# A change to a kernel

A Trainium2 kernel in Tile for eight cores. Each change is traced through the code before it is run; then its result is given, and at the end why.

## The inputs

From the reference program:

~~~python
kernel_name = 'mk_prb_d1_jaxref_r8_3da866'
~~~

The reference program's inputs, by name, type and shape, before any split over the cores:

~~~text
L0_attn_x: bfloat16 [16, 256, 128]
L0_attn_in_proj_w: bfloat16 [4, 384, 128]
L0_attn_in_proj_b: bfloat16 [4, 384]
L0_attn_out_proj_w: bfloat16 [4, 128, 128]
L0_attn_out_proj_b: bfloat16 [4, 128]
L0_attn_ffn1_w: bfloat16 [4, 512, 128]
L0_attn_ffn1_b: bfloat16 [4, 512]
L0_attn_ffn2_w: bfloat16 [4, 128, 512]
L0_attn_ffn2_b: bfloat16 [4, 128]
L0_attn_ln1_w: bfloat16 [4, 128]
L0_attn_ln1_b: bfloat16 [4, 128]
L0_attn_ln2_w: bfloat16 [4, 128]
L0_attn_ln2_b: bfloat16 [4, 128]
L0_attn_final_w: bfloat16 [128]
L0_attn_final_b: bfloat16 [128]
L0_ffn_router_prob: bfloat16 [4, 256, 4]
L0_ffn_norm_w: bfloat16 [128]
L0_ffn_norm_b: bfloat16 [128]
L0_ffn_q_w: bfloat16 [128, 128]
L0_ffn_q_b: bfloat16 [128]
L0_ffn_k_w: bfloat16 [128, 128]
L0_ffn_k_b: bfloat16 [128]
L0_ffn_v_w: bfloat16 [128, 128]
L0_ffn_v_b: bfloat16 [128]
L0_ffn_o_w: bfloat16 [128, 128]
L0_ffn_o_b: bfloat16 [128]
~~~

## The kernel

This version passes the check below. Lines that stand in the diff are not repeated here, as marked.

~~~python
import numpy as np
import ml_dtypes
from concourse import bass, mybir
from concourse.mybir import ActivationFunctionType as AF
from concourse.mybir import AluOpType as ALU
BF = mybir.dt.bfloat16
F32 = mybir.dt.float32
AX = mybir.AxisListType.X
L, D, H, T, NB = 4, 128, 16, 256, 2
EPS = 1e-5
BIG = 1.0e30
def input_shard_spec():
    return {"L0_attn_x": (("core_a", "core_b", "hbm"), None, None)}
def _bf(a):
    return np.asarray(a, np.float32).astype(ml_dtypes.bfloat16)
def _constants():
    c = {}
    p = np.arange(128)
    c["ident"] = np.eye(128)
    km = np.zeros((128, 4))
    for j in range(4):
        km[(p // 8) % 4 == j, j] = 1.0
    c["km4"] = km
    ms = np.zeros((128, 6, 128))
    sr = np.zeros((128, 4, 256))
    lc = np.zeros((128, 4, 256))
    lcf = np.zeros((128, 2, 128))
    k = np.arange(256)
    n = np.arange(128)
    mlt = np.zeros((128, 4, 128))
    idr = np.zeros((128, 4, 32))
    onx = np.zeros((128, 4, 32))
    onf = np.zeros((128, 2, 32))
    for g in range(4):
        ms[32 * g:32 * g + 3] = 1.0
        for l in range(28):
            sr[32 * g + 3 + l, :, (k % 128) % 28 == l] = 1.0
            for cc in range(5):
                ms[32 * g + 3 + l, cc] = np.where(n < 28 * cc + l, -BIG, 0.0)
        for j in range(4):
            slope = np.float64(2.0 ** (-0.5 * (4 * g + j + 1)))
            v = (np.float32(slope) * k).astype(np.float64)
            hi = _bf(v).astype(np.float64)
            mid = _bf(v - hi).astype(np.float64)
            lo = _bf(v - hi - mid).astype(np.float64)
            for r, part in enumerate((hi, mid, lo)):
                sr[32 * g + r, j] = part
                lc[32 * g + 4 + r, j] = part
            lc[32 * g + j, j] = 1.0
        for j in range(2):
            lcf[32 * g + j, j] = 1.0
    for l in range(32):
        idr[p % 32 == l, :, l] = 1.0
        for cc in range(4):
            mlt[p % 32 == l, cc, :] = np.where(n > 32 * cc + l, -BIG, 0.0)
    for j in range(4):
        onx[:, j, 8 * j:8 * j + 8] = 1.0
    for j in range(2):
        onf[:, j, 16 * j:16 * j + 16] = 1.0
    c.update(ms=ms, sr=sr, lc=lc, mlt=mlt, idr=idr, onx=onx, onf=onf, lcf=lcf)
    out, off = {}, 0
    parts = []
    for n, a in c.items():
        a2 = a.reshape(128, -1)
        out[n] = (off, a.shape[1:])
        off += a2.shape[1]
        parts.append(_bf(a2))
    return np.ascontiguousarray(np.concatenate(parts, 1)), out
def kernel(tc, ins, outs):
    nc = tc.nc
    I = {k[3:]: v[tuple(slice(None) for _ in v.shape)] for k, v in ins.items()}
    out = outs[0][:, :, :]
    V, S, G, P, SY = nc.vector, nc.scalar, nc.gpsimd, nc.tensor, nc.sync
    carr, cofs = _constants()
# ... lines 75 to 82 stand in the diff
    with ExitStack() as es:
        con = es.enter_context(tc.sbuf_pool(name="con", bufs=1))
        wk = es.enter_context(tc.sbuf_pool(name="wk", bufs=2))
        sm = es.enter_context(tc.sbuf_pool(name="sm", bufs=3))
        pb = es.enter_context(tc.sbuf_pool(name="pb", bufs=1))
        ps = es.enter_context(tc.psum_pool(name="ps", bufs=6))
        pm = es.enter_context(tc.psum_pool(name="pm", bufs=1))
        def ttile(dt=F32):
            return ps.tile([128, 512 if dt == F32 else 1024], dt, tag="t", name="t")
        def mis(b, dt=F32):
            return pm.tile([128, 512 if dt == F32 else 1024], dt, tag=f"mis{b}", name="mis")
        xin = con.tile([128, 4, 128], BF, name="xin")
        ct = con.tile([128, carr.shape[1]], BF, name="ct")
        vrow = con.tile([128, 128], BF, name="vrow")
        wnat = [con.tile([128, 12, 128], BF, name=f"wnat{l}") for l in range(L)]
        wfn = con.tile([128, 4, 128], BF, name="wfn")
        ct32 = con.tile([128, 130], F32, name="ct32")
        bc = con.tile([128, 12, 128], BF, name="bc")
        nA = cofs["ms"][0]
        V.memset(vrow[:], 0.0)
        rows, n = {}, 0
        vec = []
        for nm, ap in (
            ("ln1w", I["attn_ln1_w"]), ("ln1b", I["attn_ln1_b"]),
# ... lines 107 to 121 stand in the diff
            if part == 0:
                eng.dma_start(out=w[:, 0:3, :], in_=I["attn_in_proj_w"][l].rearrange("(c o) d -> o c d", o=128))
            elif part == 1:
                eng.dma_start(out=w[:, 3, :], in_=I["attn_out_proj_w"][l])
            elif part == 2:
                eng.dma_start(out=w[:, 4:8, :], in_=I["attn_ffn1_w"][l].rearrange("(c o) d -> o c d", o=128))
            else:
# ... lines 129 to 134 stand in the diff
        vload(S, 2)
        for i in range(3, 9):
            vload(G, i)
# ... lines 138 to 144 stand in the diff
            wload(SY, 0, part)
        for i, nm in ((8, "ffn_v_b"), (9, "ffn_o_b"), (10, "attn_final_w"), (11, "attn_final_b")):
            G.dma_start(out=bc[:, i, :], in_=I[nm].rearrange("(o d) -> o d", o=1).broadcast_to([128, 128]))
        G.dma_start(out=bc[:, 0:4, :], in_=I["attn_out_proj_b"].unsqueeze(0).broadcast_to([128, 4, 128]))
        G.dma_start(out=bc[:, 4:8, :], in_=I["attn_ffn2_b"].unsqueeze(0).broadcast_to([128, 4, 128]))
        for l in range(1, L):
            for part in range(4):
                wload(SY, l, part)
        def C(n):
            o, shp = cofs[n]
            v = ct[:, o:o + int(np.prod(shp))]
            if len(shp) == 2:
# ... lines 157 to 164 stand in the diff
        vaf = [con.tile([128, 4, 64], BF, name=f"vaf{i}") for i in range(4)]
        xfT = con.tile([128, 2, 256], F32, name="xfT")
        oTf = [con.tile([128, 256], BF, name=f"oTf{b}") for b in range(NB)]
        for i in range(4):
            V.memset(m4[i][:], 0.0)
            V.memset(m4[i][:].rearrange("p (g c) -> p g c", g=4)[:, :, 4:7], 1.0)
            V.memset(va[i][:], 0.0)
        for i in range(4):
            V.memset(m4f[i][:], 0.0)
            V.memset(vaf[i][:], 0.0)
        V.memset(xfT[:], 0.0)
        for b in range(NB):
            V.memset(oTf[b][:], 0.0)
        kmask = con.tile([128, 4, 256], BF, name="kmask")
        G.tensor_copy(kmask[:], C("km4").unsqueeze(2).broadcast_to([128, 4, 256]))
        def diag(t, nj, w):
            a = t[:]
            return bass.AP(a.tensor, a.offset, [a.ap[0], [32 * nj, 4], [32 + w, nj], [1, w]])
        vcol = con.tile([128, 128], F32, name="vcol")
        def col(nm, i=0):
# ... lines 185 to 196 stand in the diff
            t = con.tile([128, 12, 128], BF, name=f"wT{l}")
            wT[l] = t
            tv = t[:].rearrange("p a b -> p (a b)")
            pt = ttile(BF)
            for c in range(3):
                P.transpose(pt[:, c * 128:(c + 1) * 128], wnat[l][:, c, :], ident)
            S.copy(tv[:, 0:384], pt[:, 0:384])
        def prep_rest(l):
            t = wT[l]
            tv = t[:].rearrange("p a b -> p (a b)")
            pt = ttile(BF)
            for c in range(3, 8):
                P.transpose(pt[:, (c - 3) * 128:(c - 2) * 128], wnat[l][:, c, :], ident)
            V.tensor_copy(tv[:, 384:1024], pt[:, 0:640])
            pt = ttile(BF)
            for c in range(8, 12):
                P.transpose(pt[:, (c - 8) * 128:(c - 7) * 128], wnat[l][:, c, :], ident)
            S.copy(tv[:, 1024:1536], pt[:, 0:512])
            bvb = wk.tile([128, 128], BF, tag="bvb", name="bvb")
            G.tensor_copy(bvb[:], col("bi", 3 * l + 2).broadcast_to([128, 128]))
            pt = ttile()
            P.matmul(pt[:, 0:128], bvb[:], t[:, 3, :], start=True, stop=True)
            V.tensor_tensor(bcx[:, l, :], pt[:, 0:128], bc[:, l, :], ALU.add)
        def stats(src, b):
            st = sm.tile([128, 2, 6], F32, tag=f"st{b}", name="st")
            mv = sm.tile([128, 2, 2], F32, tag=f"mv{b}", name="mv")
            rs = sm.tile([128, 2], F32, tag=f"rs{b}", name="rs")
            for i in range(2):
# ... lines 225 to 246 stand in the diff
        def input_norm(b):
            xi = xin[:, 2 * b:2 * b + 2, :]
            mv, rs = stats(xi, b)
            for i in range(2):
# ... lines 251 to 260 stand in the diff
            P.matmul(pq[:, 0:256], W[:, 0, :], xT[:], start=True, stop=True)
# ... lines 262 to 349 stand in the diff
                    ph = ttile()
# ... lines 351 to 374 stand in the diff
            for i in range(2):
                V.tensor_scalar(xnf[b][:, i, :], x[b][:, i, :], mv[:, i, 0:1], rs[:, i:i + 1], ALU.subtract, ALU.mult)
            G.tensor_tensor(base[b][:], x[b][:], xin[:, 2 * b:2 * b + 2, :], ALU.add)
            G.tensor_tensor(base[b][:], base[b][:], bc[:, 11, :].unsqueeze(1).broadcast_to([128, 2, 128]), ALU.add)
            for e in range(4):
                m = 128 >> e
                pp = slice(64 * (e % 2), 64 * (e % 2) + 64)
                G.tensor_tensor(base[b][pp, e // 2, 0:m], base[b][pp, e // 2, 0:m], bc[pp, 9, 0:m], ALU.add)
        def f_branch(b):
            t0 = 256 * b
            lcf = C("lcf")
            px = ttile()
            for i in range(2):
                P.transpose(px[:, i * 128:(i + 1) * 128], xnf[b][:, i, :], ct32[:, 0:128])
            for e in range(4):
# ... lines 390 to 441 stand in the diff
                for lhs, c0 in (("v", 0), ("s", 256)):
                    for kb in range(2):
                        for g, r in enumerate(RGS):
# ... lines 445 to 451 stand in the diff
                V.tensor_tensor(oTf[b][0:m, ts_], po[0:m, ts_], rc[0:m, ts_], ALU.mult)
            yield 2.0
            pa = ttile()
            for i in range(2):
                P.matmul(pa[:, i * 128:(i + 1) * 128], oTf[b][:, i * 128:(i + 1) * 128], wfT[:, 1, :], start=True, stop=True)
            for e in range(4):
                m = 128 >> e
                pp = slice(64 * (e % 2), 64 * (e % 2) + 64)
                o = (e // 2) * 128
                V.tensor_tensor(base[b][pp, e // 2, 0:m], pa[pp, o:o + m], base[b][pp, e // 2, 0:m], ALU.add)
            yield 1.5
        every = [con.tile([128, 8, 256], BF, name=f"every{b}") for b in range(NB)]
        ov = out.rearrange("(r b) (q p) d -> b p r q d", r=8, p=128)
        def finish(b):
            mv, rs = stats(x[b], b)
            mine = con.tile([128, 2, 128], BF, name=f"mine{b}")
            xc = wk.tile([128, 2, 128], F32, tag="xfin", name="xfin")
            for i in range(2):
                V.scalar_tensor_tensor(xc[:, i, :], x[b][:, i, :], mv[:, i, 0:1], bc[:, 10, :], ALU.subtract, ALU.mult)
            for i in range(2):
                V.scalar_tensor_tensor(mine[:, i, :], xc[:, i, :], rs[:, i:i + 1], base[b][:, i, :], ALU.mult, ALU.add)
            with tc.collective(replica_groups=[list(range(8))], shared_outs=[every[b][:]], sems=1) as cc:
                (recv,) = cc.sems
                inc = cc.remote_dma_broadcast_einops(every[b][:], mine[:].rearrange("p a d -> p (a d)"), remote_sem=recv, repeat="R p f -> S p R f")
                cc.wait_inc(recv, inc, acquire=[every[b][:]])
            ev = every[b][:].rearrange("p r (k d) -> p r k d", d=128)
            SY.dma_start(out=ov[b, :, :, 0], in_=ev[:, :, 0])
            S.dma_start(out=ov[b, :, :, 1], in_=ev[:, :, 1])
            yield 8
        def stream0():
            input_norm(0)
            yield 1.5
            prep_qkv(0)
            vec_setup()
            yield 1.0
            for l in range(L):
# ... lines 488 to 494 stand in the diff
                    if l + 1 < L and k_ == 16:
                        prep_rest(l + 1)
                    yield dt
            yield from finish(0)
        def stream1():
            yield 1.0
            input_norm(1)
            yield 1.5
            f_weights()
            yield 1.0
            f_norm(1)
            yield 2.0
            yield from f_branch(1)
            for l in range(L):
                yield from layer(1, l)
            yield from finish(1)
        def stream2():
            yield 2.6
            f_norm(0)
# ... lines 514 to 519 stand in the diff
            t, i, s = heapq.heappop(heap)
            try:
                heapq.heappush(heap, (t + next(s), i, s))
            except StopIteration:
                pass
~~~

## The check

Each version is built for the chip and then run in the instruction-level simulator with its race detector on. The run must end, and the outputs must be finite and agree with the reference within bounds. A version can fail by a data race, a semaphore race, a deadlock, NaN or inf, wrong values, a read of memory that it has not written, or a refusal by the build. The simulator fills memory that was never written with NaN and refuses most reads of bytes that still belong to an earlier tile. Tile gives a tile its slot at its first write; tiles of one tag take their slots in the order in which the code first writes them, while other ready work may be reordered; a deadlock over slots is found when the kernel is built.

## Change 1, to the kernel above

~~~diff
--- before.py
+++ after.py
@@ -75,8 +75,8 @@
     ctab = nc.inline_tensor(carr, name="ctab")
     c32 = np.zeros((128, 130), np.float32)
     c32[:, :128] = np.eye(128)
-    for j in range(2):
-        c32[(np.arange(128) // 16) % 2 == j, 128 + j] = 1.0
+    c32[(np.arange(128) // 16) % 2 == 1, 128] = -1.0
+    c32[:, 129] = EPS
     ctab32 = nc.inline_tensor(c32, name="ctab32")
     from contextlib import ExitStack
     import heapq
@@ -107,15 +107,20 @@
             ("bi", I["attn_in_proj_b"].rearrange("l (c d) -> (l c) d", d=128)),
             ("nw", I["ffn_norm_w"].rearrange("(o d) -> o d", o=1)),
             ("nb", I["ffn_norm_b"].rearrange("(o d) -> o d", o=1)),
-            ("qb", I["ffn_q_b"].rearrange("(o d) -> o d", o=1)),
+            ("qb", None),
             ("ln2w", I["attn_ln2_w"]), ("ln2b", I["attn_ln2_b"]),
             ("b1", I["attn_ffn1_b"].rearrange("l (c d) -> (l c) d", d=128)),
         ):
             rows[nm] = n
             vec.append((n, ap))
-            n += ap.shape[0]
+            n += ap.shape[0] if ap is not None else 2
         def vload(eng, i):
             r, ap = vec[i]
+            if ap is None:
+                for j in range(2):
+                    src = I["ffn_q_b"].rearrange("(o g j d) -> j o g d", o=1, g=4, j=2)[j].unsqueeze(2).broadcast_to([1, 4, 2, 16])
+                    eng.dma_start(out=vrow[r + j:r + j + 1, :].rearrange("o (g h d) -> o g h d", g=4, h=2), in_=src)
+                return
             eng.dma_start(out=vrow[r:r + ap.shape[0], :], in_=ap)
         def wload(eng, l, part):
             w = wnat[l]
@@ -129,6 +134,8 @@
                 eng.dma_start(out=w[:, 8:12, :], in_=I["attn_ffn2_w"][l].rearrange("o (c d) -> o c d", d=128))
         SY.dma_start(out=xin[:], in_=I["attn_x"].rearrange("b (q p) d -> p (b q) d", p=128))
         S.dma_start(out=ct[:, 0:nA], in_=ctab[:, 0:nA])
+        S.dma_start(out=ct32[:], in_=ctab32[:])
+        S.preload_act_table_set("natural_log_exp_and_others")
         wload(SY, 0, 0)
         vload(S, 0)
         vload(S, 1)
@@ -138,7 +145,6 @@
         SY.dma_start(out=wfn[:, 0, :], in_=I["ffn_q_w"])
         SY.dma_start(out=wfn[:, 1, :], in_=I["ffn_k_w"])
         S.dma_start(out=ct[:, nA:], in_=ctab[:, nA:])
-        G.dma_start(out=ct32[:], in_=ctab32[:])
         SY.dma_start(out=wfn[:, 2, :], in_=I["ffn_v_w"])
         SY.dma_start(out=wfn[:, 3, :], in_=I["ffn_o_w"])
         for part in (1, 2, 3):
@@ -157,8 +163,6 @@
                 v = v.rearrange("p (a b) -> p a b", a=shp[0])
             return v
         ident = C("ident")
-        nhalf = con.tile([128, 4], F32, name="nhalf")
-        V.memset(nhalf[:], -0.5)
         m4 = [con.tile([128, 128], BF, name=f"m4_{i}") for i in range(4)]
         m4f = [con.tile([128, 128], BF, name=f"m4f_{i}") for i in range(4)]
         va = [con.tile([128, 4, 128], BF, name=f"va{i}") for i in range(4)]
@@ -185,12 +189,15 @@
             return vcol[:, rows[nm] + i:rows[nm] + i + 1]
         qs8 = float(8 ** -0.5)
         bqs = con.tile([128, 4], F32, name="bqs")
+        bqf = con.tile([128, 2], F32, name="bqf")
         bcx = con.tile([128, 4, 128], F32, name="bcx")
         wT = {}
         def vec_setup():
             vps = ttile(BF)
             P.transpose(vps[:, :128], vrow[:], ident)
             V.tensor_copy(vcol[:], vps[:, :128])
+            for j in range(2):
+                V.tensor_scalar(bqf[:, j:j + 1], col("qb", j), float(128 ** -0.5), None, ALU.mult)
             for l in range(L):
                 V.tensor_scalar(bqs[:, l:l + 1], col("bi", 3 * l), qs8, None, ALU.mult)
         def prep_qkv(l):
@@ -225,22 +232,30 @@
                 V.bn_stats(st[:, i, :], src[:, i, :])
             for i in range(2):
                 V.bn_aggr(mv[:, i, :], st[:, i, :])
-            G.tensor_scalar(rs[:], mv[:, :, 1], EPS, None, ALU.add)
-            G.tensor_tensor(rs[:], rs[:], nhalf[:, 0:2], ALU.pow)
+            S.activation(rs[:], mv[:, :, 1], AF.Ln, bias=ct32[:, 129:130])
+            S.activation(rs[:], rs[:], AF.Exp, scale=-0.5)
             return mv, rs
-        def norm_T(src, b, wcol, bcol, tag):
+        def norm_T(src, b, wcol, bcol, first):
             mv, rs = stats(src, b)
-            nmr = sm.tile([128, 2], F32, tag=f"nmr{b}", name="nmr")
-            V.tensor_scalar(nmr[:], mv[:, :, 0], -1.0, None, ALU.mult)
-            G.tensor_tensor(nmr[:], nmr[:], rs[:], ALU.mult)
             xh = wk.tile([128, 2, 128], BF, tag=f"xh{b}", name="xh")
-            G.tensor_scalar(xh[:, 0, :], src[:, 0, :], rs[:, 0:1], nmr[:, 0:1], ALU.mult, ALU.add)
-            S.activation(xh[:, 1, :], src[:, 1, :], AF.Identity, bias=nmr[:, 1:2], scale=rs[:, 1:2])
+            if first:
+                V.tensor_scalar(xh[:, 0, :], src[:, 0, :], mv[:, 0, 0:1], rs[:, 0:1], ALU.subtract, ALU.mult)
+            else:
+                S.preload_act_table_set("gelu_and_others")
+                nmr = sm.tile([128, 1], F32, tag=f"nmr{b}", name="nmr")
+                G.tensor_tensor(nmr[:], mv[:, 0, 0:1], rs[:, 0:1], ALU.mult)
+                G.tensor_scalar(xh[:, 0, :], src[:, 0, :], rs[:, 0:1], nmr[:], ALU.mult, ALU.subtract)
+            V.tensor_scalar(xh[:, 1, :], src[:, 1, :], mv[:, 1, 0:1], rs[:, 1:2], ALU.subtract, ALU.mult)
+            yield 1.3
             pt = mis(b, BF)
-            for i in (1, 0):
+            for i in ((0, 1) if first else (1, 0)):
                 P.transpose(pt[:, i * 128:(i + 1) * 128], xh[:, i, :], ident)
             xT = wk.tile([128, 256], BF, tag=f"xT{b}", name="xT")
-            V.tensor_scalar(xT[:], pt[:, 0:256], wcol, bcol, ALU.mult, ALU.add)
+            if first:
+                V.tensor_scalar(xT[:], pt[:, 0:256], wcol, bcol, ALU.mult, ALU.add)
+            else:
+                S.activation(xT[:], pt[:, 0:256], AF.Identity, bias=bcol, scale=wcol)
+            yield 0.9
             return xT
         x = [con.tile([128, 2, 128], F32, name=f"x{b}") for b in range(NB)]
         base = [con.tile([128, 2, 128], F32, name=f"base{b}") for b in range(NB)]
@@ -251,10 +266,22 @@
                 V.tensor_scalar(x[b][:, i, :], xi[:, i, :], mv[:, i, 0:1], rs[:, i:i + 1], ALU.subtract, ALU.mult)
         def RG(g):
             return slice(32 * g, 32 * g + 32)
+        RGS = [RG(g) for g in range(4)]
+        def plain(steps, dt):
+            for start, fin in steps:
+                start()
+                fin()
+                yield dt
+        def pipeline(steps, dt):
+            steps[0][0]()
+            for i, (_, fin) in enumerate(steps):
+                if i + 1 < len(steps):
+                    steps[i + 1][0]()
+                fin()
+                yield dt
         def layer(b, l):
             W = wT[l]
-            xT = norm_T(x[b], b, col("ln1w", l), col("ln1b", l), "xT")
-            yield 2.2
+            xT = yield from norm_T(x[b], b, col("ln1w", l), col("ln1b", l), True)
             xb = wk.tile([128, 2, 128], F32, tag=f"xb{b}", name="xb")
             pq = mis(b)
             P.matmul(pq[:, 256:512], W[:, 1, :], xT[:], start=True, stop=True)
@@ -262,88 +289,99 @@
             kT = wk.tile([128, 256], BF, tag=f"kT{b}", name="kT")
             S.copy(kT[:], pq[:, 256:512])
             qT = wk.tile([128, 256], BF, tag=f"qT{b}", name="qT")
-            S.activation(qT[:], pq[:, 0:256], AF.Identity, bias=bqs[:, l:l + 1], scale=qs8)
+            V.tensor_scalar(qT[:], pq[:, 0:256], qs8, bqs[:, l:l + 1], ALU.mult, ALU.add)
             kx = wk.tile([128, 4, 256], BF, tag=f"kx{b}", name="kx")
             V.tensor_tensor(kx[:], kT[:].unsqueeze(1).broadcast_to([128, 4, 256]), kmask[:], ALU.mult)
             yield 1.8
             sr, ms, lc, mlt, idr = (C(n_) for n_ in ("sr", "ms", "lc", "mlt", "idr"))
-            RGS = [RG(g) for g in range(4)]
-            for qb, jj in ((0, 0), (1, 0), (1, 1)):
+            def s_step(qb, jj, gs):
                 nj = 4 if qb == 0 else 2
                 js = slice(nj * jj, nj * jj + nj)
                 kw = 128 * (qb + 1)
-                ts_ = [ttile()[:].rearrange("p (j k) -> p j k", j=nj) for _ in range(4)]
-                for o, r in zip(ts_, RGS):
-                    P.matmul(o, qT[r, 128 * qb:128 * qb + 128], kx[r, js, 0:kw], start=True, stop=False, skip_group_check=True)
-                yield 0.6
-                if qb:
-                    for o, r in zip(ts_, RGS):
-                        P.matmul(o[:, :, 0:128], ms[r, 5, :], sr[r, js, 0:128], start=False, stop=True, skip_group_check=True)
-                for c in range(5):
-                    a, w = kw - 128 + 28 * c, min(28, 128 - 28 * c)
-                    for o, r in zip(ts_, RGS):
-                        P.matmul(o[:, :, a:a + w], ms[r, c, :], sr[r, js, a:a + w], start=False, stop=True, skip_group_check=True)
-                yield 0.8
-                for g, o in enumerate(ts_):
-                    V.tensor_reduce(m4[2 * b + qb][:, 32 * g + nj * jj:32 * g + nj * jj + nj], o, AX, ALU.max, negate=True)
-                yield 1.1
+                ts_ = []
+                def start():
+                    for g in gs:
+                        o = ttile()[:].rearrange("p (j k) -> p j k", j=nj)
+                        ts_.append(o)
+                        P.matmul(o, qT[RGS[g], 128 * qb:128 * qb + 128], kx[RGS[g], js, 0:kw], start=True, stop=False, skip_group_check=True)
+                def fin():
+                    if qb:
+                        for o, g in zip(ts_, gs):
+                            P.matmul(o[:, :, 0:128], ms[RGS[g], 5, :], sr[RGS[g], js, 0:128], start=False, stop=True, skip_group_check=True)
+                    for c in range(5):
+                        a, w = kw - 128 + 28 * c, min(28, 128 - 28 * c)
+                        for o, g in zip(ts_, gs):
+                            P.matmul(o[:, :, a:a + w], ms[RGS[g], c, :], sr[RGS[g], js, a:a + w], start=False, stop=True, skip_group_check=True)
+                    for o, g in zip(ts_, gs):
+                        V.tensor_reduce(m4[2 * b + qb][:, 32 * g + nj * jj:32 * g + nj * jj + nj], o, AX, ALU.max, negate=True)
+                return start, fin
+            yield from pipeline([s_step(qb, jj, gs) for qb, jj in ((0, 0), (1, 0), (1, 1)) for gs in ((0, 1), (2, 3))], 1.25)
             G.tensor_tensor(xb[:], x[b][:], bcx[:, l, :].unsqueeze(1).broadcast_to([128, 2, 128]), ALU.add)
+            pv = mis(b)
+            for i in range(2):
+                P.matmul(pv[:, i * 128:(i + 1) * 128], xT[:, i * 128:(i + 1) * 128], W[:, 2, :], start=True, stop=True)
+            for i in range(2):
+                S.copy(diag(va[2 * b + i], 4, 8), pv[:, i * 128:(i + 1) * 128].rearrange("p (g j d) -> p g j d", g=4, j=4))
+            yield 0.6
             pr = mis(b, BF)
             for i in range(2):
                 P.transpose(pr[:, i * 128:(i + 1) * 128], m4[2 * b + i][:], ident)
             R = wk.tile([128, 256], BF, tag=f"R{b}", name="R")
             V.tensor_copy(R[:], pr[:, 0:256])
-            pv = mis(b)
-            for i in range(2):
-                P.matmul(pv[:, i * 128:(i + 1) * 128], xT[:, i * 128:(i + 1) * 128], W[:, 2, :], start=True, stop=True)
-            for i in range(2):
-                S.copy(diag(va[2 * b + i], 4, 8), pv[:, i * 128:(i + 1) * 128].rearrange("p (g j d) -> p g j d", g=4, j=4))
-            yield 0.9
+            yield 0.5
             p0 = pb.tile([128, 16, 256], BF, tag=f"p0{b}", name="p0")
             p1 = pb.tile([128, 16, 128], BF, tag=f"p1{b}", name="p1")
-            for kb, jj in ((0, 0), (0, 1), (1, 0)):
+            def t_step(kb, jj, gs):
                 nj = 2 if kb == 0 else 4
                 q0 = 128 * kb
-                ts_ = [ttile()[:].rearrange("p (j q) -> p j q", j=nj) for _ in range(4)]
-                for j in range(nj):
-                    for o, r in zip(ts_, RGS):
-                        P.matmul(o[:, j, :], kx[r, nj * jj + j, q0:q0 + 128], qT[r, q0:256], start=(j == 0), stop=False, skip_group_check=True)
-                yield 0.6
-                for j in range(nj):
-                    for o, r in zip(ts_, RGS):
-                        P.matmul(o[:, j, :], lc[r, nj * jj + j, q0:q0 + 128], R[r, q0:256], start=False, stop=True, skip_group_check=True)
-                for c in range(4):
-                    for o, r in zip(ts_, RGS):
-                        P.matmul(o[:, :, 32 * c:32 * c + 32], mlt[r, c, :], idr[r, 0:nj, :], start=False, stop=True, skip_group_check=True)
-                yield 0.7
-                pk = p0 if kb == 0 else p1
-                for g, o in enumerate(ts_):
-                    S.activation(pk[:, 4 * g + nj * jj:4 * g + nj * jj + nj, :], o, AF.Exp)
-                yield 0.9
+                ts_ = []
+                def start():
+                    for g in gs:
+                        ts_.append(ttile()[:].rearrange("p (j q) -> p j q", j=nj))
+                    for j in range(nj):
+                        for o, g in zip(ts_, gs):
+                            P.matmul(o[:, j, :], kx[RGS[g], nj * jj + j, q0:q0 + 128], qT[RGS[g], q0:256], start=(j == 0), stop=False, skip_group_check=True)
+                def fin():
+                    for j in range(nj):
+                        for o, g in zip(ts_, gs):
+                            P.matmul(o[:, j, :], lc[RGS[g], nj * jj + j, q0:q0 + 128], R[RGS[g], q0:256], start=False, stop=True, skip_group_check=True)
+                    for c in range(4):
+                        for o, g in zip(ts_, gs):
+                            P.matmul(o[:, :, 32 * c:32 * c + 32], mlt[RGS[g], c, :], idr[RGS[g], 0:nj, :], start=False, stop=True, skip_group_check=True)
+                    pk = p0 if kb == 0 else p1
+                    for o, g in zip(ts_, gs):
+                        S.activation(pk[:, 4 * g + nj * jj:4 * g + nj * jj + nj, :], o, AF.Exp)
+                return start, fin
+            yield from pipeline([t_step(kb, jj, gs) for kb, jj in ((1, 0), (0, 0), (0, 1)) for gs in ((0, 1), (2, 3))], 1.05)
             po = mis(b)
             onx = C("onx")
+            def pv_mm(kb, j, first):
+                pk = p1 if kb else p0
+                for c0 in (0, 256):
+                    for g, r in enumerate(RGS):
+                        lhs = onx[:, j, :] if c0 else va[2 * b + kb][:, g, 32 * j:32 * j + 32]
+                        P.matmul(po[r, c0 + 128 * kb:c0 + 256], lhs, pk[:, 4 * g + j, :], start=(first and c0 == 0), stop=True, skip_group_check=True)
             for j in range(4):
-                for lhs, c0 in (("v", 0), ("s", 256)):
-                    for g, r in enumerate(RGS):
-                        vs = [va[2 * b + i][:, g, 32 * j:32 * j + 32] for i in range(2)] if lhs == "v" else [onx[:, j, :]] * 2
-                        P.matmul(po[r, c0:c0 + 256], vs[0], p0[:, 4 * g + j, :], start=(j == 0 and c0 == 0), stop=True, skip_group_check=True)
-                    for g, r in enumerate(RGS):
-                        vs = [va[2 * b + i][:, g, 32 * j:32 * j + 32] for i in range(2)] if lhs == "v" else [onx[:, j, :]] * 2
-                        P.matmul(po[r, c0 + 128:c0 + 256], vs[1], p1[:, 4 * g + j, :], start=False, stop=True, skip_group_check=True)
+                pv_mm(1, j, j == 0)
+            for j in range(2):
+                pv_mm(0, j, False)
+            yield 1.0
+            for j in range(2, 4):
+                pv_mm(0, j, False)
             rc = wk.tile([128, 256], F32, tag=f"rc{b}", name="rc")
-            V.reciprocal(rc[:], po[:, 256:512])
+            S.activation(rc[:], po[:, 256:512], AF.Ln)
+            S.activation(rc[:], rc[:], AF.Exp, scale=-1.0)
             oT = wk.tile([128, 256], BF, tag=f"oT{b}", name="oT")
             V.tensor_tensor(oT[:], po[:, 0:256], rc[:], ALU.mult)
-            yield 2.0
+            yield 2.4
             pa = mis(b)
             for i in range(2):
                 P.matmul(pa[:, i * 128:(i + 1) * 128], oT[:, i * 128:(i + 1) * 128], W[:, 3, :], start=True, stop=True)
             V.tensor_tensor(x[b][:], pa[:, 0:256].rearrange("p (a d) -> p a d", a=2), xb[:], ALU.add)
-            yield 1.0
-            xT2 = norm_T(x[b], b, col("ln2w", l), col("ln2b", l), "xT2")
+            yield 0.9
+            xT2 = yield from norm_T(x[b], b, col("ln2w", l), col("ln2b", l), False)
             xb2 = wk.tile([128, 2, 128], F32, tag=f"xb{b}", name="xb2")
             G.tensor_tensor(xb2[:], x[b][:], bc[:, 4 + l, :].unsqueeze(1).broadcast_to([128, 2, 128]), ALU.add)
-            yield 2.2
             hT = wk.tile([128, 4, 256], BF, tag=f"hT{b}", name="hT")
             for c in range(4):
                 if c % 2 == 0:
@@ -351,24 +389,28 @@
                 pc = ph[:, (c % 2) * 256:(c % 2) * 256 + 256]
                 P.matmul(pc, W[:, 4 + c, :], xT2[:], start=True, stop=True)
                 S.activation(hT[:, c, :], pc, AF.Gelu, bias=col("b1", 4 * l + c))
+            S.preload_act_table_set("natural_log_exp_and_others")
             yield 1.8
             py = mis(b)
             for i in range(2):
                 for c in range(4):
                     P.matmul(py[:, i * 128:(i + 1) * 128], hT[:, c, i * 128:(i + 1) * 128], W[:, 8 + c, :], start=(c == 0), stop=(c == 3))
             V.tensor_tensor(x[b][:], py[:, 0:256].rearrange("p (a d) -> p a d", a=2), xb2[:], ALU.add)
-            yield 1.0
+            yield 1.2
         wfT = con.tile([128, 2, 128], BF, name="wfT")
-        wfT32 = con.tile([128, 2, 128], F32, name="wfT32")
-        qf = con.tile([128, 512], F32, name="qf")
-        kxf = con.tile([128, 2, 512], F32, name="kxf")
-        xfb = con.tile([128, 2, 256], BF, name="xfb")
+        wqk = con.tile([128, 2, 2, 128], BF, name="wqk")
+        qf = con.tile([128, 2, 512], BF, name="qf")
+        kxf = con.tile([128, 2, 512], BF, name="kxf")
+        xfb = con.tile([128, 2, 2, 256], BF, name="xfb")
         xnf = [con.tile([128, 2, 128], F32, name=f"xnf{b}") for b in range(NB)]
         def f_weights():
             pt = ttile(BF)
             for c in range(4):
                 P.transpose(pt[:, c * 128:(c + 1) * 128], wfn[:, c, :], ident)
-            V.tensor_copy(wfT32[:].rearrange("p a b -> p (a b)"), pt[:, 0:256])
+            for c in range(2):
+                pj = pt[:, c * 128:(c + 1) * 128].rearrange("p (g j d) -> p j g d", g=4, j=2)
+                for j in range(2):
+                    V.tensor_copy(wqk[:, c, j, :].rearrange("p (g h d) -> p g h d", g=4, h=2), pj[:, j].unsqueeze(2).broadcast_to([128, 4, 2, 16]))
             V.tensor_copy(wfT[:].rearrange("p a b -> p (a b)"), pt[:, 256:512])
         def f_norm(b):
             mv, rs = stats(x[b], b)
@@ -390,52 +432,67 @@
                 m = 128 >> e
                 ts_ = slice(64 * e, 64 * e + 64)
                 V.tensor_scalar(xfT[0:m, b, ts_], px[0:m, ts_], col("nw")[0:m, :], col("nb")[0:m, :], ALU.mult, ALU.add)
-            S.copy(xfb[:, b, :], xfT[:, b, :])
+            S.copy(xfb[:, b, 0, :], xfT[:, b, :])
+            V.tensor_tensor(xfb[:, b, 1, :], xfT[:, b, :], xfb[:, b, 0, :], ALU.subtract)
             yield 1.2
-            pq = ttile()
-            P.matmul(pq[:, 0:256], wfT32[:, 0, :], xfT[:, b, :], start=True, stop=True)
-            P.matmul(pq[:, 256:512], wfT32[:, 1, :], xfT[:, b, :], start=True, stop=True)
-            V.tensor_scalar(qf[:, t0:t0 + 256], pq[:, 0:256], col("qb"), float(128 ** -0.5), ALU.add, ALU.mult)
-            for j in range(2):
-                S.activation(kxf[:, j, t0:t0 + 256], pq[:, 256:512], AF.Copy, scale=ct32[:, 128 + j:129 + j])
+            for c in range(2):
+                pq = ttile()
+                for j in range(2):
+                    for part in range(2):
+                        P.matmul(pq[:, 256 * j:256 * j + 256], wqk[:, c, j, :], xfb[:, b, part, :], start=(part == 0), stop=(part == 1))
+                for j in range(2):
+                    o = pq[:, 256 * j:256 * j + 256]
+                    if c == 0:
+                        S.activation(qf[:, j, t0:t0 + 256], o, AF.Identity, bias=bqf[:, j:j + 1], scale=float(128 ** -0.5))
+                    else:
+                        kh = wk.tile([128, 256], BF, tag="kh", name="kh")
+                        S.copy(kh[:], o)
+                        V.scalar_tensor_tensor(kxf[:, j, t0:t0 + 256], kh[:], ct32[:, 128:129], o, ALU.mult, ALU.add)
+                yield 1.5
             pv = ttile()
             for i in range(2):
-                P.matmul(pv[:, i * 128:(i + 1) * 128], xfb[:, b, i * 128:(i + 1) * 128], wfT[:, 0, :], start=True, stop=True)
+                P.matmul(pv[:, i * 128:(i + 1) * 128], xfb[:, b, 0, i * 128:(i + 1) * 128], wfT[:, 0, :], start=True, stop=True)
             for i in range(2):
                 V.tensor_tensor(
                     diag(vaf[2 * b + i], 2, 16), pv[:, i * 128:(i + 1) * 128].rearrange("p (g j d) -> p g j d", g=4, j=2),
                     bc[:, 8, :].rearrange("p (g j d) -> p g j d", g=4, j=2), ALU.add)
-            yield 1.5
-            RGS = [RG(g) for g in range(4)]
-            for qb in range(2):
-                ts_ = [ttile()[:].rearrange("p (j k) -> p j k", j=2) for _ in range(4)]
-                for o, r in zip(ts_, RGS):
-                    P.matmul(o, qf[r, t0 + 128 * qb:t0 + 128 * qb + 128], kxf[r, :, t0:t0 + 256], start=True, stop=True)
-                yield 1.2
-                for g, o in enumerate(ts_):
-                    V.tensor_reduce(m4f[2 * b + qb][:, 32 * g:32 * g + 2], o, AX, ALU.max, negate=True)
-                yield 1.2
+            yield 0.6
+            def fs_step(qb, gs):
+                ts_ = []
+                def start():
+                    for g in gs:
+                        ts_.append(ttile()[:].rearrange("p (j k) -> p j k", j=2))
+                    for j in range(2):
+                        for o, g in zip(ts_, gs):
+                            P.matmul(o[:, j, :], qf[RGS[g], j, t0 + 128 * qb:t0 + 128 * qb + 128], kxf[RGS[g], j, t0:t0 + 256], start=(j == 0), stop=True, skip_group_check=True)
+                def fin():
+                    for o, g in zip(ts_, gs):
+                        V.tensor_reduce(m4f[2 * b + qb][:, 32 * g:32 * g + 2], o, AX, ALU.max, negate=True)
+                return start, fin
+            yield from plain([fs_step(qb, gs) for qb in range(2) for gs in ((0, 1), (2, 3))], 1.25)
             pr = ttile(BF)
             for i in range(2):
                 P.transpose(pr[:, i * 128:(i + 1) * 128], m4f[2 * b + i][:], ident)
             R = wk.tile([128, 256], BF, tag="Rf", name="Rf")
             V.tensor_copy(R[:], pr[:, 0:256])
             yield 0.8
-            pf = []
-            for kb in range(2):
-                pk = pb.tile([128, 8, 256], BF, tag=f"pf{kb}", name="pf")
-                pf.append(pk)
-                ts_ = [ttile()[:].rearrange("p (j k) -> p j k", j=2) for _ in range(4)]
-                for j in range(2):
-                    for o, r in zip(ts_, RGS):
-                        P.matmul(o[:, j, :], kxf[r, j, t0 + 128 * kb:t0 + 128 * kb + 128], qf[r, t0:t0 + 256], start=(j == 0), stop=False, skip_group_check=True)
-                yield 1.2
-                for j in range(2):
-                    for o, r in zip(ts_, RGS):
-                        P.matmul(o[:, j, :], lcf[r, j, :], R[r, :], start=False, stop=True, skip_group_check=True)
-                for g, o in enumerate(ts_):
-                    S.activation(pk[:, 2 * g:2 * g + 2, :], o, AF.Exp)
-                yield 1.2
+            pf = [pb.tile([128, 8, 256], BF, tag=f"pf{kb}", name="pf") for kb in range(2)]
+            def ft_step(kb, gs):
+                ts_ = []
+                def start():
+                    for g in gs:
+                        ts_.append(ttile()[:].rearrange("p (j k) -> p j k", j=2))
+                    for j in range(2):
+                        for o, g in zip(ts_, gs):
+                            P.matmul(o[:, j, :], kxf[RGS[g], j, t0 + 128 * kb:t0 + 128 * kb + 128], qf[RGS[g], j, t0:t0 + 256], start=(j == 0), stop=False, skip_group_check=True)
+                def fin():
+                    for j in range(2):
+                        for o, g in zip(ts_, gs):
+                            P.matmul(o[:, j, :], lcf[RGS[g], j, :], R[RGS[g], :], start=False, stop=True, skip_group_check=True)
+                    for o, g in zip(ts_, gs):
+                        S.activation(pf[kb][:, 2 * g:2 * g + 2, :], o, AF.Exp)
+                return start, fin
+            yield from plain([ft_step(kb, gs) for kb in range(2) for gs in ((0, 1), (2, 3))], 1.05)
             po = ttile()
             onf = C("onf")
             for j in range(2):
@@ -445,7 +502,8 @@
                             v_ = vaf[2 * b + kb][:, g, 32 * j:32 * j + 32] if lhs == "v" else onf[:, j, :]
                             P.matmul(po[r, c0:c0 + 256], v_, pf[kb][:, 2 * g + j, :], start=(j == 0 and c0 == 0 and kb == 0), stop=True, skip_group_check=True)
             rc = wk.tile([128, 256], F32, tag="rcf", name="rcf")
-            V.reciprocal(rc[:], po[:, 256:512])
+            S.activation(rc[:], po[:, 256:512], AF.Ln)
+            S.activation(rc[:], rc[:], AF.Exp, scale=-1.0)
             for e in range(4):
                 m = 128 >> e
                 ts_ = slice(64 * e, 64 * e + 64)
@@ -488,7 +546,7 @@
                 k_ = 0
                 for dt in layer(0, l):
                     k_ += 1
-                    if l == 0 and k_ == 4:
+                    if l == 0 and k_ == 5:
                         prep_rest(0)
                     if l + 1 < L and k_ == 13:
                         prep_qkv(l + 1)
@@ -514,6 +572,7 @@
             yield 30.0
             for dt in f_branch(0):
                 yield dt * 2.5
+        order = es.enter_context(tc.manual_schedule(engines={mybir.EngineType.PE, mybir.EngineType.Activation}))
         heap = [(0.0, i, s) for i, s in enumerate((stream0(), stream1(), stream2()))]
         heapq.heapify(heap)
         while heap:
~~~

### Trace

1. The diff, in order:
   - `c32` columns 128 and 129 become a 0/-1 mask and EPS.
   - Row "qb" becomes two `vrow` rows, filled by two DMAs.
   - `ct32` moves to the S queue and a table preload is added. `nhalf` goes and `bqf` [128,2] comes.
   - `stats` uses Ln/Exp on ScalarE. `norm_T` becomes a generator.
   - `qT` moves to VectorE. The score loops become `pipeline` steps of two "t" tiles. `pv` moves ahead of `pr`, and `po` is accumulated p1 first. The reciprocals become Ln/Exp.
   - The f branch takes bf16 `qf`, `kxf`, `wqk` and `xfb`, with `plain` steps.
   - `prep_rest(0)` moves to `k_ == 5`. `manual_schedule` fixes the PE and Activation order.

2. Do the "qb" rows shift another vector? Counts are ln1w 4, ln1b 4, bi 12, nw 1, nb 1, qb 2, ln2w 4, ln2b 4, b1 16, so 48 of 128 rows. `rows[nm]` is taken before `n` grows, so each name keeps its own start. For j=0 the source is [1,4,1,16] broadcast to [1,4,2,16], and the destination row splits as g=4, h=2, d=16. Shapes agree. Index 5 falls in `range(3, 9)`, so G loads it before `vec_setup` transposes `vrow`.

3. Who writes the new constants? `S.dma_start(out=ct32[:], in_=ctab32[:])` writes all 130 columns before any stream traces `stats`, and Tile tracks that dependency. Column 129 is EPS, so `rs` = exp(-0.5·ln(var+EPS)), the old power. The argument is positive, so Ln stays finite.

4. Is `norm_T` the same function? For `first`, both halves compute (x-mean)·rs. Otherwise half 0 uses `nmr` = mean·rs, then x·rs - nmr, which is equal. GpSimd touches only SBUF here. `xT` on ScalarE is scale·in + bias, with [128,1] operands. `yield from` returns `xT`. `mv` and `rs` are consumed before the first yield, so three buffers suffice. The preloads change tables only; as the Trainium skill's ScalarE page states, loads are normally put before activations that need them, so a Ln from another stream after the gelu preload is covered.

5. Can the fixed PE/Activation order exhaust six "t" slots? In `pipeline`, `steps[0][0]()` takes two and `steps[1][0]()` two more; `fin` of step 0 releases two; the yield leaves two live. A middle trip again rises to four and falls to two. The last trip starts nothing and leaves zero. Stream 0 and stream 1 in layers give 4+2 = 6 at worst. Stream 2 in `plain` adds two only while both others rest at two, again 6. `prep_rest(0)` at yield 5 adds one at a time to at most four live. Every holder's `fin` can run from operations earlier in code order, and slots come from a free pool. No cycle follows.

6. The one-buffer tags: `mis{b}` is used as pt, pq, pt, pv, pr, po, pa in turn. pv is read by both `S.copy` calls before pr is written. po lives across `yield 1.0`, but that stream takes no other `mis(b)` then. `pf0`/`pf1` are shared by the two f branches. Stream 1's branch starts near 5.5 and its visible yields sum to about 18, while stream 2 waits through `yield 30.0`, so the reads precede the later writes in code order. Eight banks are used in all.

7. Does stream order still supply weights? Layer yields are 2 (norm), 1, 6, 1, 1, 6, 1, 1, 1, 2, 1, 1 = 24. `prep_rest(0)` at 5 precedes the `bcx` read after yield 9. `prep_qkv(l+1)` at 13 and `prep_rest(l+1)` at 16 both occur. Stream 1 enters its layers around 24 on the clock, behind stream 0's preparation.

8. Does the p1-first order break `po`? `pv_mm(1, 0, True)` at c0=0 starts each quadrant and clears the bank's bits there, writing columns 128:256. At c0=256, `start` is False, bits are clear, so 384:512 is overwritten. Later kb=0 writes 0:256: the first half is clear and overwrites, the second accumulates. The sum part behaves alike. This matches the Trainium skill's PSUM page on written bits per bank and quadrant. j=1..3 add as before.

9. Are pair steps sound in PSUM? Each tile receives one row group, `RGS[g]`, and g=0 and g=1 have separate banks. In `fs_step`, j=0 starts and j=1 writes clear columns. `t_step` keeps the passing arithmetic with gs in pairs; its arguments are bound per call, so no late-binding index arises. R is copied before that pipeline begins.

10. Is the f branch's algebra right? `wqk[:, c, j]` repeats head j's 16 columns in h=0 and h=1, matching the bias layout. `kh` is bf16(k). `kxf` is kh·0+k rounded for h=0, and k-kh for h=1. The contraction over 32 rows yields q·(hi+lo) once, not doubled. `xfb` parts 0 and 1 sum to x nearly at fp32. q is rounded to bf16, as the main attention's q already is, and the same `qf` feeds maximum and exponent passes. `bqf` is pre-scaled, so scale·q + scale·bias equals the former (q+b)·scale.

11. Operand legality: `scalar_tensor_tensor` takes `kh` from SBUF and `o` from PSUM, one PSUM tensor. The fp32 matmuls became bf16 on both sides. `wqk` copies read PSUM through a [4,2,16] view on VectorE.

12. Can Ln/Exp of the sums fail? `onx` covers 8·4 = 32 rows per quadrant and `onf` 16·2 = 32, so all of `po[:, 256:512]` is written. Each sum holds a term near one after maximum subtraction, so Ln is finite and exp(-ln s) is 1/s. `oT` then multiplies PSUM by SBUF.

13. In `finish`, the ScalarE output DMA under fixed order waits for the collective, which needs only earlier work on all cores. Later stream 1 work is delayed, not required by it.

14. Nothing found fails. The riskiest access is the sixth live "t" tile, closed by `fin()` preceding every yield; the residual risk is bf16 q accuracy, and how the builder treats `manual_schedule`. The forecast is a pass.

Verdict before the run: it passes the check (chance of passing: 82 in 100).

### Result

The version passed the check.

## Why change 1 passed

A near version deadlocked:

~~~text
concourse.bass_interp.DeadlockException: Deadlock detected!
Tile t_2064 (needed by I-2066, InstMatmult from kernel.py::338) is waiting for a slot of tag 't' (without tag= or offset=, a tile's tag is its name) of pool 'ps' (bufs=6); all of that tag's slots are held by t_2024, t_2025, t_2036, t_2038, t_2054, t_2055.
If the tiles on a line above must be live at the same time, raise bufs= for their tag or give some of them another tag.
Core 0, ins I-2067, InstMatmult from kernel.py::338 deadlocked waiting for instruction I-2066, InstMatmult from kernel.py::338 to start in instruction I-2067
[cut]
~~~

From that version to this one:

~~~diff
--- before.py
+++ after.py
@@ -268,4 +268,9 @@
             return slice(32 * g, 32 * g + 32)
         RGS = [RG(g) for g in range(4)]
+        def plain(steps, dt):
+            for start, fin in steps:
+                start()
+                fin()
+                yield dt
         def pipeline(steps, dt):
             steps[0][0]()
@@ -465,5 +470,5 @@
                         V.tensor_reduce(m4f[2 * b + qb][:, 32 * g:32 * g + 2], o, AX, ALU.max, negate=True)
                 return start, fin
-            yield from pipeline([fs_step(qb, gs) for qb in range(2) for gs in ((0, 1), (2, 3))], 1.25)
+            yield from plain([fs_step(qb, gs) for qb in range(2) for gs in ((0, 1), (2, 3))], 1.25)
             pr = ttile(BF)
             for i in range(2):
@@ -488,5 +493,5 @@
                         S.activation(pf[kb][:, 2 * g:2 * g + 2, :], o, AF.Exp)
                 return start, fin
-            yield from pipeline([ft_step(kb, gs) for kb in range(2) for gs in ((0, 1), (2, 3))], 1.05)
+            yield from plain([ft_step(kb, gs) for kb in range(2) for gs in ((0, 1), (2, 3))], 1.05)
             po = ttile()
             onf = C("onf")
~~~

The place most easily broken is tag "t": `bufs=6`, with PE and Activation order pinned by `manual_schedule`. The deciding rule comes from the code and the message: a tile takes its slot at its first write, and on a fixed PE queue a matmul waiting for a slot stands ahead of the later matmuls whose results would free one.

A `pipeline` step starts the next pair before `fin()` of the current one, so it peaks at four tiles and leaves two live across each inner yield. Two layer streams therefore need at most 4 + 2 = 6. `f_branch(0)`, which runs after `yield 30.0` alongside both layer streams, would with `pipeline` leave another pair live: three resting pairs fill all six slots, and the next `start()` needs a seventh.

The near version's message shows this: t_2064 waits while t_2024, t_2025, t_2036, t_2038, t_2054 and t_2055 hold every slot. Line 338 of the near version is the matmul in `t_step`'s `start()`, so a layer stream asks for the seventh slot. The holders' numbers fall into three pairs, which fits one per stream, though the message does not name the streams.

`plain` calls `start()`, then `fin()`, then yields, so the f branch carries no pair over a yield. The worst case becomes 4 + 2 + 0, or 2 + 2 + 2, which is six. The other f-branch tiles (`px`, `pq`, `pv`, `pr`, `po`, `pa`) are written and read between two yields wherever those lines are printed.

On a chip. No chip run of this version is shown, and a pass in the simulator leaves that open.

The trace in hindsight. Step 5 decided it: it counted 4 + 2 and 2 + 2 + 2 against six slots, and the near version's run confirms that a pair carried over a yield by the f branch would overfill the tag.

Step 14 is false in "closed by `fin()` preceding every yield". `pipeline` also calls `fin()` before every yield, and the near version, which used it in the f branch, deadlocked. What closes it is that `plain` issues no next `start()` before the yield, so zero tiles stay live there instead of two.

The pass settles the doubts left open in step 14 for this check: bf16 q accuracy, and how the builder takes `manual_schedule`. The counts in steps 2, 6, 7 and 8 recompute as stated. Step 6 is false in its order of the `mis{b}` tiles: the code writes pt, pq, pv, pr, po, pa, then the second norm's pt, then py, which the step leaves out. Each of these is read before the next is written, so its conclusion stands.

To carry over. When interleaved streams share one tile tag under a fixed engine order, add up what each suspended stream holds at its yields plus the running stream's peak, and compare that with `bufs`; a software pipeline that starts its next step early holds tiles across the yield, while a start-finish-yield loop holds none.
